# A change to a kernel

A Trainium2 kernel in Tile for eight cores. Each change is traced through the code before it is run; then its result is given, and at the end why.

## The inputs

From the reference program:

~~~python
kernel_name = 'mk_prb_d1_jaxref_r8_52eec8'
~~~

The reference program's inputs, by name, type and shape, before any split over the cores:

~~~text
L0_attn_x: bfloat16 [8, 1024, 128]
L0_attn_W_qkv: bfloat16 [128, 384]
L0_attn_W_o: bfloat16 [128, 128]
L0_ffn_centroids: bfloat16 [8, 128]
L0_ffn_ln_g: bfloat16 [8, 128]
L0_ffn_ln_b: bfloat16 [8, 128]
L0_ffn_w1: bfloat16 [8, 512, 128]
L0_ffn_b1: bfloat16 [8, 512]
L0_ffn_w2: bfloat16 [8, 128, 512]
L0_ffn_b2: bfloat16 [8, 128]
~~~

## The kernel

This version passes the check below.

~~~python
import numpy as np
import ml_dtypes
from contextlib import ExitStack
from concourse import mybir
import concourse.bass as bass
from concourse.libnrt import PhysicalAddress, get_dma_mask_from_physical, logical_to_physical_core_id
BF = mybir.dt.bfloat16
F16 = mybir.dt.float16
F32 = mybir.dt.float32
ALU = mybir.AluOpType
ACT = mybir.ActivationFunctionType
AX = mybir.AxisListType
ET = mybir.EngineType
ALLC = ("core_a", "core_b", "hbm")
EPS = 1e-5
CAP = 64
def input_shard_spec():
    return {
        "L0_attn_x": (ALLC, None, None),
        "L0_ffn_ln_g": (ALLC, None),
        "L0_ffn_ln_b": (ALLC, None),
        "L0_ffn_w1": (ALLC, None, None),
        "L0_ffn_b1": (ALLC, None),
        "L0_ffn_w2": (ALLC, None, None),
    }
def _consts():
    p = np.arange(128)
    tri = (p[:, None] < p[None, :]).astype(np.float64)
    cm = (np.arange(32)[None, :] >= (p % 32)[:, None]).astype(np.float64)
    gm = ((p % 4)[:, None] == (np.arange(32) // 8)[None, :]).astype(np.float64)
    hm = ((p % 4)[:, None] == np.arange(4)[None, :]).astype(np.float64)
    e64 = np.tile(64.0 * np.arange(8), 8)[None, :].repeat(128, 0)
    prio = np.tile(8.0 - np.arange(8), 8)[None, :].repeat(128, 0)
    return np.concatenate([tri, cm, gm, hm, e64, prio], 1).astype(ml_dtypes.bfloat16)
def kernel(tc, ins, outs):
    nc = tc.nc
    out = outs[0]
    V, S, G, T = nc.vector, nc.scalar, nc.gpsimd, nc.tensor
    c2_np = _consts()
    c2_d = nc.inline_tensor(c2_np, name="cst")
    groups = [list(range(8))]
    with ExitStack() as stack:
        sb = stack.enter_context(tc.sbuf_pool(name="sb", bufs=1))
        dp = stack.enter_context(tc.tile_pool(name="dp", bufs=1, space=bass.MemoryType.DRAM))
        psp = stack.enter_context(tc.psum_pool(name="psp", bufs=1))
        def pa(dt=F32, n=512):
            return psp.tile([128, n], dt, name="pa", tag="pa", bufs=5)
        def pf(dt=F32, n=512):
            return psp.tile([128, n], dt, name="pf", tag="pf", bufs=3)
        def sbt(shape, dt, name):
            return sb.tile(shape, dt, name=name)
        wl1 = sbt([128, 8, 512], BF, "wl1")
        wl2 = sbt([128, 8, 512], BF, "wl2")
        land = [sbt([128, 7, 2, 128], BF, f"land{k}") for k in range(4)]
        cc = stack.enter_context(tc.collective(
            replica_groups=groups, shared_outs=[wl1[:], wl2[:]] + [t[:] for t in land], sems=6))
        stack.enter_context(tc.manual_schedule(engines={ET.PE, ET.Activation, ET.DVE, ET.Pool, ET.SP}))
        x = sbt([128, 8, 128], BF, "x")
        xr = ins["L0_attn_x"][0].rearrange("(b p) d -> p b d", p=128)
        wq = sbt([128, 3, 128], BF, "wq")
        cent = sbt([8, 128], BF, "cent")
        w1 = sbt([128, 4, 128], BF, "w1")
        lg = sbt([128, 1], BF, "lg")
        lb = sbt([128, 1], BF, "lb")
        c2 = sbt([128, c2_np.shape[1]], BF, "c2")
        b1 = sbt([1, 512], BF, "b1")
        w2 = sbt([128, 512], BF, "w2")
        b2 = sbt([128, 4, 128], BF, "b2")
        xp = sbt([128, 4, 2, 128], BF, "xp")
        wo = sbt([128, 128], BF, "wo")
        S.preload_act_table_set("natural_log_exp_and_others")
        nc.sync.dma_start(out=x[:, 0:4, :], in_=xr[:, 0:4, :])
        nc.sync.dma_start(out=x[:, 4:8, :], in_=xr[:, 4:8, :])
        nc.sync.dma_start(out=wq[:], in_=ins["L0_attn_W_qkv"][:, :].rearrange("d (t n) -> d t n", t=3))
        nc.sync.dma_start(out=cent[:], in_=ins["L0_ffn_centroids"][:, :])
        nc.sync.dma_start(out=w1[:], in_=ins["L0_ffn_w1"][0].rearrange("(p c) d -> p c d", c=4))
        nc.sync.dma_start(out=lg[:], in_=ins["L0_ffn_ln_g"][:, :].rearrange("o d -> d o"))
        nc.sync.dma_start(out=lb[:], in_=ins["L0_ffn_ln_b"][:, :].rearrange("o d -> d o"))
        nc.sync.dma_start(out=c2[:], in_=c2_d[:, :])
        nc.sync.dma_start(out=b1[:], in_=ins["L0_ffn_b1"][:, :])
        nc.sync.dma_start(out=w2[:], in_=ins["L0_ffn_w2"][0])
        nc.sync.dma_start(out=wo[:], in_=ins["L0_attn_W_o"][:, :])
        b2r = ins["L0_ffn_b2"][:, :].rearrange("(q h) d -> h q d", h=2)
        for h in range(2):
            nc.sync.dma_start(out=b2[64 * h:64 * h + 64], in_=b2r[h:h + 1].broadcast_to([64, 4, 128]))
        nc.sync.dma_start(out=xp[:], in_=ins["L0_attn_x"][0].rearrange("(k p t) d -> p k t d", p=128, t=2))
        tri, cm, gm = c2[:, 0:128], c2[:, 128:160], c2[:, 160:192]
        e64, prio = c2[:, 196:260], c2[:, 260:324]
        ones = sbt([128, 128], BF, "ones")
        V.memset(ones[:], 1.0)
        ident = sbt([128, 128], BF, "ident")
        G.affine_select(out=ident[:], in_=ones[:], pattern=[[-1, 128]], compare_op=ALU.is_equal, fill=0.0, base=0, channel_multiplier=1)
        eps1 = sbt([128, 1], F32, "eps1")
        V.memset(eps1[:], EPS)
        A = sbt([128, 128], BF, "A")
        cen = sbt([128, 128], BF, "cen")
        V.tensor_scalar(cen[:], ident[:], -1.0 / 128, None, ALU.add)
        iot = sbt([128, 512], F16, "iot")
        G.iota(iot[:], pattern=[[1, 512]], base=0, channel_multiplier=0, allow_small_or_imprecise_dtypes=True)
        sidx = sbt([128, 4], F32, "sidx")
        G.iota(sidx[:], pattern=[[128, 4]], base=0, channel_multiplier=1, allow_small_or_imprecise_dtypes=True)
        vm = sbt([128, 3, 8, 128], BF, "vm")
        V.memset(vm[:, 0:2].rearrange("p j b n -> p (j b n)").bitcast(F32), 0.0)
        kx = sbt([128, 32, 4, 32], BF, "kx")
        vx = sbt([128, 32, 128], BF, "vx")
        G.memset(vx[:].rearrange("p c n -> p (c n)").bitcast(F32), 0.0)
        Sf = sbt([128, 32, 128], BF, "Sf")
        G.memset(Sf[:].rearrange("p c n -> p (c n)").bitcast(F32), 0.0)
        xT = sbt([128, 1024], BF, "xT")
        st = sbt([128, 8, 6], F32, "st")
        mv = sbt([128, 8, 2], F32, "mv")
        mu = mv[:, :, 0]
        var = mv[:, :, 1]
        wc = sbt([128, 3, 128], BF, "wc")
        wks = sbt([128, 16], F32, "wks")
        cT = sbt([128, 8], BF, "cT")
        w1t = sbt([128, 512], BF, "w1t")
        h_ps = pf()
        for _ in range(28):
            T.matmul(h_ps[:, 0:80], ones[:], ones[:, 0:80], start=True, stop=True)
        for h in range(2):
            xt_ps = pa(BF, 512)
            for b in range(4):
                T.transpose(xt_ps[:, 128 * b:128 * b + 128], x[:, 4 * h + b, :], ident[:])
            S.copy(xT[:, 512 * h:512 * h + 512], xt_ps[:])
        wk_ps = pf(F32, 128)
        T.matmul(wk_ps[:], cen[:], wq[:, 1, :].rearrange("p (g h e) -> p g e h", g=4, h=4), start=True, stop=True)
        ct_ps = pf(BF, 8)
        T.transpose(ct_ps[:], cent[:], ident[0:8, 0:8])
        wm_ps = pa(F32, 256)
        T.matmul(wm_ps[:, 0:128], cen[:], wq[:, 0, :].rearrange("p (g h e) -> p g e h", g=4, h=4), start=True, stop=True)
        T.matmul(wm_ps[:, 128:256], cen[:], wq[:, 2, :], start=True, stop=True)
        wt_ps = pf(BF, 1024)
        for c in range(4):
            T.transpose(wt_ps[:, 128 * c:128 * c + 128], w1[:, c, :], ident[:])
        def ghe(t):
            return t.rearrange("p (g e h) -> p g h e", g=4, h=4)
        for b in range(6):
            V.bn_stats(st[:, b, :], x[:, b, :])
        V.tensor_reduce(wks[:].rearrange("p (g h) -> p g h", h=4), ghe(wk_ps[:]), axis=AX.X, op=ALU.add)
        V.bn_stats(st[:, 6, :], x[:, 6, :])
        V.tensor_scalar(wks[:], wks[:], 0.125, None, ALU.mult)
        V.bn_stats(st[:, 7, :], x[:, 7, :])
        V.tensor_tensor(wc[:, 0, :].rearrange("p (g e h) -> p g e h", g=4, h=4), wk_ps[:].rearrange("p (g e h) -> p g e h", g=4, h=4),
                        wks[:].rearrange("p (g h) -> p g h", h=4).unsqueeze(2).broadcast_to([128, 4, 8, 4]), ALU.subtract)
        for b in range(8):
            V.bn_aggr(mv[:, b, :], st[:, b, :])
        S.copy(cT[:], ct_ps[:])
        S.copy(wc[:, 1:3, :].rearrange("p t n -> p (t n)"), wm_ps[:])
        S.copy(w1t[:], wt_ps[:, 0:512])
        lnv = sbt([128, 8], F32, "lnv")
        sa = sbt([128, 8, 3], F32, "sa")
        nm1, r1p, r1 = sa[:, :, 0], sa[:, :, 1], sa[:, :, 2]
        al = sbt([128, 8], F32, "al")[:]
        r1sq = sbt([128, 8], F32, "r1sq")
        S.activation(lnv[:], var, ACT.Ln, bias=eps1[:])
        S.activation(r1sq[:], lnv[:], ACT.Exp, scale=-1.0)
        lgf = sbt([128, 1], F32, "lgf")
        G.tensor_copy(lgf[:], lg[:])
        G.tensor_scalar(A[:], ident[:], lgf[:], None, ALU.mult)
        G.tensor_scalar(A[0:1, :], ones[0:1, :], lgf[0:1, :], -1.0, ALU.mult, ALU.mult)
        G.tensor_copy(A[:, 0:1], lb[:])
        hm = sbt([128, 4], F32, "hm")
        G.tensor_copy(hm[:], c2[:, 192:196])
        qT = sbt([128, 1024], BF, "qT")
        v = sbt([128, 8, 128], BF, "v")
        kn = sbt([128, 8, 128], BF, "kn")
        ssq = sbt([128, 128], F32, "ssq")
        sq = sbt([128, 1024], BF, "sq")
        kk_ps = [pa() for _ in range(2)]
        af_ps = pf(F32, 72)
        def kmm(h):
            for b in range(4):
                T.matmul(kk_ps[h][:, 128 * b:128 * b + 128], xT[:, 512 * h + 128 * b:512 * h + 128 * b + 128], wc[:, 0, :], start=True, stop=True)
            S.square(sq[:, 512 * h:512 * h + 512], kk_ps[h][:])
        v_ps = []
        def vmm(h):
            v_ps.append(pa())
            for b in range(4):
                T.matmul(v_ps[h][:, 128 * b:128 * b + 128], xT[:, 512 * h + 128 * b:512 * h + 128 * b + 128], wc[:, 2, :], start=True, stop=True)
        T.matmul(af_ps[:, 64:72], ones[:], cT[:], start=True, stop=True)
        for b in range(8):
            T.matmul(af_ps[:, 8 * b:8 * b + 8], xT[:, 128 * b:128 * b + 128], cT[:], start=True, stop=True)
        kmm(0)
        S.activation(r1, lnv[:], ACT.Exp, scale=-0.5)
        kmm(1)
        vmm(0)
        def e3(t):
            return t.rearrange("p (b e) -> p b e", e=8)
        def be(t):
            return t.unsqueeze(2).broadcast_to([128, 8, 8])
        def h3(t):
            return t.rearrange("p (b h) -> p b h", h=16)
        def bh(t):
            return t.unsqueeze(2).broadcast_to([128, 8, 16])
        vv = sbt([128, 8], F32, "vv")
        r8 = sbt([128, 8], F32, "r8")
        aff = sbt([128, 64], F32, "aff")
        tmp = sbt([128, 64], F32, "tmp")
        mx = sbt([128, 8], F32, "mx")
        eq = sbt([128, 64], F32, "eq")
        m2 = sbt([128, 8], F32, "m2")
        oh = sbt([128, 64], BF, "oh")
        lim = sbt([128, 8], F32, "lim")
        lnv2 = sbt([128, 8], F32, "lnv2")
        r12 = sbt([128, 8], F32, "r12")
        nm2 = sbt([128, 8], F32, "nm2")
        xh = sbt([128, 8, 128], BF, "xh")
        G.memset(xh[:, :, 0:1], 1.0)
        def sumsq(i):
            V.tensor_reduce(ssq[:, 16 * i:16 * i + 16].rearrange("p (g h) -> p g h", h=4), ghe(sq[:, 128 * i:128 * i + 128]), axis=AX.X, op=ALU.add)
        V.tensor_tensor(e3(tmp[:]), af_ps[:, 64:72].unsqueeze(1).broadcast_to([128, 8, 8]), be(mu), ALU.mult)
        V.tensor_tensor(vv[:], var, r1sq[:], ALU.mult)
        V.tensor_tensor(aff[:], af_ps[:, 0:64], tmp[:], ALU.subtract)
        V.tensor_scalar(r8[:], r1sq[:], 0.125, None, ALU.mult)
        V.tensor_reduce(mx[:], e3(aff[:]), axis=AX.X, op=ALU.max)
        sumsq(0)
        V.tensor_tensor(e3(eq[:]), e3(aff[:]), be(mx[:]), ALU.is_equal)
        sumsq(1)
        V.tensor_tensor(eq[:], eq[:], prio, ALU.mult)
        sumsq(2)
        S.activation(lnv2[:], vv[:], ACT.Ln, bias=eps1[:])
        V.tensor_tensor(lnv2[:], lnv2[:], lnv[:], ALU.add)
        V.tensor_reduce(m2[:], e3(eq[:]), axis=AX.X, op=ALU.max)
        V.tensor_tensor(al, mx[:], r1, ALU.mult)
        sumsq(3)
        V.tensor_tensor(e3(oh[:]), e3(eq[:]), be(m2[:]), ALU.is_equal)
        wf_ps = pf()
        T.matmul(wf_ps[:], A[:], w1t[:], start=True, stop=False)
        T.matmul(wf_ps[:], ident[0:1, :], b1[:].rearrange("o (p c) -> o c p", c=4), start=False, stop=True)
        q_ps = [pa() for _ in range(2)]
        def qmm(h):
            T.matmul(q_ps[h][:], wc[:, 1, :], xT[:, 512 * h:512 * h + 512], start=True, stop=True)
        qmm(0)
        cum_ps = pf(F32, 64)
        oh4 = oh[:].rearrange("p (g t e) -> p g t e", t=2, e=8)
        cum4 = cum_ps[:].rearrange("p (g t e) -> p g t e", t=2, e=8)
        T.matmul(cum4[:, :, 0, :], tri, oh4[:, :, 0, :], start=True, stop=False)
        T.matmul(cum4[:, :, 0, :], ones[0:1, :], e64[0:1, 0:32].rearrange("o (g e) -> o g e", e=8), start=False, stop=True)
        T.matmul(cum4[:, :, 1, :], tri, oh4[:, :, 1, :], start=True, stop=False)
        T.matmul(cum4[:, :, 1, :], ones[0:1, :], e64[0:1, 0:32].rearrange("o (g e) -> o g e", e=8), start=False, stop=False)
        T.matmul(cum4[:, :, 1, :], ones[:], oh4[:, :, 0, :], start=False, stop=True)
        sp = sbt([128, 2, 4, 3], F32, "sp")
        alp = sbt([128, 2, 4, 1], F32, "alp")
        xp2 = sbt([128, 4, 2, 128], F32, "xp2")
        def pair(src, dst, n, name):
            bounce = dp.tile([128, 8 * n], F32, name=name)
            nc.sync.dma_start(out=bounce[:], in_=src)
            br = bounce[:].rearrange("(q t) (k h s) -> h q t k s", t=2, h=2, s=n)
            def read():
                for h in range(2):
                    for t in range(2):
                        nc.sync.dma_start(out=dst[64 * h:64 * h + 64, t], in_=br[h, :, t])
            return read
        def xres(k, t, eng=S):
            sc, sh = sp[:, t, k, 1:2], sp[:, t, k, 0:1]
            if eng is S:
                S.activation(xp2[:, k, t, :], xp[:, k, t, :], ACT.Identity, bias=sh, scale=sc)
            else:
                eng.tensor_scalar(xp2[:, k, t, :], xp[:, k, t, :], sc, sh, ALU.mult, ALU.add)
        G.tensor_tensor(nm1, mu, r1, ALU.mult)
        G.tensor_scalar(r1p, r1, 1.0, None, ALU.add)
        G.tensor_scalar(nm1, nm1, -1.0, None, ALU.mult)
        G.memset(vm[:, 2].rearrange("p b n -> p (b n)").bitcast(F32), 0.0)
        G.memset(kx[:, 16:32].rearrange("p c h s -> p (c h s)").bitcast(F32), 0.0)
        sp_read = pair(sa[:].rearrange("p b s -> p (b s)"), sp, 3, "sbounce")
        sumsq(4)
        V.tensor_tensor(tmp[:], oh[:], e64, ALU.mult)
        sumsq(5)
        V.tensor_reduce(lim[:], e3(tmp[:]), axis=AX.X, op=ALU.add)
        S.copy(v[:, 0:4, :].rearrange("p b d -> p (b d)"), v_ps[0][:])
        S.activation(r12[:], lnv2[:], ACT.Exp, scale=-0.5)
        sumsq(6)
        V.tensor_scalar(lim[:], lim[:], CAP - 0.5, None, ALU.add)
        sumsq(7)
        V.scalar_tensor_tensor(nm2[:], mu, -1.0, r12[:], ALU.mult, ALU.mult)
        wp1 = sbt([128, 512], BF, "wp1")
        S.copy(wp1[:], wf_ps[:])
        cc.remote_dma_broadcast_einops(wl1[:], wp1[:], remote_sem=cc.sems[0], repeat="R p f -> S p R f")
        cc.wait_inc(cc.sems[0], 16, acquire=[wl1[:]])
        for b in range(4):
            G.tensor_scalar(xh[:, b, 1:128], x[:, b, 1:128], r12[:, b:b + 1], nm2[:, b:b + 1], ALU.mult, ALU.add)
        S.copy(qT[:, 0:512], q_ps[0][:])
        vmm(1)
        S.copy(v[:, 4:8, :].rearrange("p b d -> p (b d)"), v_ps[1][:])
        for j in range(3):
            nc.sync.dma_start(out=vm[0:32 * j + 32, j, :, :], in_=v[0:32 * j + 32, :, :])
        qmm(1)
        w2t_ps = pf(BF, 1024)
        for c in range(4):
            T.transpose(w2t_ps[:, 128 * c:128 * c + 128], w2[:, c:512:4], ident[:])
        h_ps = pf()
        for _ in range(2):
            T.matmul(h_ps[:], xT[:, 0:128], xT[:, 0:512], start=True, stop=True)
        pos = sbt([128, 8], F32, "pos")
        posh = sbt([128, 8], F16, "posh")
        ovf = sbt([128, 8], BF, "ovf")
        P = sbt([128, 8, 512], BF, "P")
        def knorm(h):
            V.tensor_tensor(
                kn[:, 4 * h:4 * h + 4, :].rearrange("p b (g e h) -> p (b g) e h", g=4, h=4),
                kk_ps[h][:].rearrange("p (x e h) -> p x e h", e=8, h=4),
                ssq[:, 64 * h:64 * h + 64].rearrange("p (x h) -> p x h", h=4).unsqueeze(2).broadcast_to([128, 16, 8, 4]), ALU.mult)
        def onehot(b, eng=V):
            eng.tensor_scalar(P[:, b, :], iot[:], pos[:, b:b + 1], None, ALU.is_equal)
        V.tensor_tensor(tmp[:], cum_ps[:], oh[:], ALU.mult)
        V.tensor_tensor(h3(ssq[:]), h3(ssq[:]), bh(r8[:]), ALU.mult)
        S.activation(ssq[:], ssq[:], ACT.Ln, bias=eps1[:])
        S.activation(ssq[:], ssq[:], ACT.Exp, scale=-0.5)
        S.activation(al, al, ACT.Exp, scale=-1.0)
        V.tensor_reduce(pos[:], e3(tmp[:]), axis=AX.X, op=ALU.add)
        V.tensor_tensor(ovf[:], pos[:], lim[:], ALU.is_ge)
        V.scalar_tensor_tensor(pos[:], ovf[:], 4096.0, pos[:], ALU.mult, ALU.add)
        for b in range(4):
            onehot(b)
        V.tensor_copy(posh[:], pos[:])
        prow = dp.tile([1, 1024], F16, name="prow")
        pb = sbt([128, 1024], F16, "pb")
        nc.sync.dma_start(out=prow[0].rearrange("(b p) -> p b", p=128), in_=posh[:])
        sp_read()
        nc.sync.dma_start(out=pb[:], in_=prow[:].broadcast_to([128, 1024]))
        V.tensor_tensor(h3(ssq[:]), h3(ssq[:]), bh(r1sq[:]), ALU.mult)
        knorm(0)
        knorm(1)
        V.tensor_scalar(al, al, 1.0, None, ALU.add)
        V.reciprocal(al, al)
        wp2 = sbt([128, 512], BF, "wp2")
        S.copy(wp2[:], w2t_ps[:, 0:512])
        for b in range(4, 8):
            G.tensor_scalar(xh[:, b, 1:128], x[:, b, 1:128], r12[:, b:b + 1], nm2[:, b:b + 1], ALU.mult, ALU.add)
        def vexp(i):
            for h in range(4):
                for j in range(4):
                    G.tensor_copy(
                        vx[32 * h:32 * h + 32].rearrange("s (b j) (g h d) -> s j b g h d", j=4, g=4, h=4)[:, j, 4 * i:4 * i + 4, :, h, :],
                        v[32 * j:32 * j + 32, 4 * i:4 * i + 4, :].rearrange("s b (g h d) -> s b g h d", g=4, h=4)[:, :, :, h, :])
        vexp(0)
        cc.remote_dma_broadcast_einops(wl2[:], wp2[:], remote_sem=cc.sems[1], repeat="R p f -> S p R f")
        cc.wait_inc(cc.sems[1], 16, acquire=[wl2[:]])
        cnt = sbt([1, 8], F32, "cnt")
        flag = sbt([1, 1], F32, "flag")
        I32 = mybir.dt.int32
        over = [None]
        def count():
            n_ps = pf(F32, 8)
            T.matmul(n_ps[0:1, :], ones[:, 0:1], ovf[:], start=True, stop=True)
            S.activation(cnt[:], n_ps[0:1, :], ACT.Copy, accum_out=flag[:])
        def load():
            over[0] = nc.values_load(flag[:].bitcast(I32), engines=[ET.PE, ET.Activation, ET.DVE],
                                     skip_runtime_bounds_check_because="only compared with zero")
        PT = sbt([128, 4, 1024], BF, "PT")
        def ptr(h, eng=V):
            for q in range(4):
                eng.tensor_scalar(PT[:, q, 512 * h:512 * h + 512], pb[:, 512 * h:512 * h + 512], sidx[:, q:q + 1], None, ALU.is_equal)
        kT = sbt([128, 1024], BF, "kT")
        def kexp(i):
            if i:
                for h in range(4):
                    nc.sync.dma_start(out=kx[h::4, 16:32, h, :], in_=kT[h::4, 512:1024].rearrange("p (c s) -> p c s", s=32))
                return
            for h in range(4):
                V.tensor_scalar(kx[:, 16 * i:16 * i + 16, h, :], kT[:, 512 * i:512 * i + 512].rearrange("p (c s) -> p c s", s=32), hm[:, h:h + 1], None, ALU.mult)
        def ktr(i):
            kt_ps = pa(BF, 512)
            for b in range(4):
                T.transpose(kt_ps[:, 128 * b:128 * b + 128], kn[:, 4 * i + b, :], ident[:])
            S.copy(kT[:, 512 * i:512 * i + 512], kt_ps[:])
        S.copy(qT[:, 512:1024], q_ps[1][:])
        xs = sbt([128, 8, 4, 64], BF, "xs")
        def dispatch(g):
            xs_ps = pf()
            for t in range(2):
                T.matmul(xs_ps[:], xh[:, 2 * g + t, :], P[:, 2 * g + t, :], start=(t == 0), stop=(t == 1))
            S.copy(xs[:, :, g, :], xs_ps[:].rearrange("p (e s) -> p e s", s=64))
        hT = sbt([128, 2, 8, 4, 128], BF, "hT")
        ys = sbt([128, 2, 2, 4, 128], BF, "ys")
        def up(i, e, eng, bank=pf):
            h_ps = bank()
            for f in range(4):
                T.matmul(h_ps[:, 128 * f:128 * f + 128], wl1[:, e, 128 * f:128 * f + 128],
                         xs[:, e, 2 * i:2 * i + 2, :].rearrange("p g s -> p (g s)"), start=True, stop=True)
            dst = hT[:, i, e, :, :].rearrange("p f s -> p (f s)")
            if eng is S:
                S.activation(dst, h_ps[:], ACT.Relu)
            else:
                V.tensor_scalar(dst, h_ps[:], 0.0, None, ALU.max)
        def down(i, g, mid=None, parts=1):
            n = 4 // parts
            y_ps = [pf(F32, 128 * n) for _ in range(parts)]
            for q in range(4):
                if mid and q == n:
                    mid()
                for f in range(4):
                    for t in range(2):
                        e = 2 * q + t
                        T.matmul(y_ps[q // n][64 * t:64 * t + 64, 128 * (q % n):128 * (q % n) + 128], hT[:, i, e, f, 64 * g:64 * g + 64],
                                 wl2[:, e, 128 * f:128 * f + 128], start=(q % n == 0 and f == 0), stop=(f == 3),
                                 tile_position=(0, 64 * t), skip_group_check=True)
            def fin(p=0):
                q = slice(n * p, n * p + n)
                V.tensor_tensor(ys[:, i, g, q, :], y_ps[p][:].rearrange("p (q d) -> p q d", q=n), b2[:, q, :], ALU.add)
            return fin
        b2w = sbt([1, 8, 128], BF, "b2w")
        nc.sync.dma_start(out=b2w[:], in_=ins["L0_ffn_b2"][:, :].unsqueeze(0))
        mk = sbt([128, 8, 8], F32, "mk")
        mp = sbt([128, 2, 4, 8], F32, "mp")
        xo = sbt([128, 256], BF, "xo")
        ho = sbt([128, 4, 256], BF, "ho")
        identf = sbt([128, 128], F32, "identf")
        def overflow():
            V.tensor_copy(identf[:], ident[:])
            V.tensor_tensor(mk[:], oh[:].rearrange("p (b e) -> p b e", e=8), be(ovf[:]), ALU.mult)
            V.tensor_tensor(mk[:], mk[:], be(al), ALU.mult)
            m_ps = pf(F32, 64)
            for t in range(2):
                for h in range(2):
                    T.matmul(m_ps[64 * h:64 * h + 64, 32 * t:32 * t + 32], identf[:, t::2], mk[:, h::2, :],
                             start=True, stop=True, tile_position=(0, 64 * h))
            V.tensor_copy(mp[:].rearrange("p t k e -> p (t k e)"), m_ps[:])
            for k in range(4):
                xo_ps = pf(BF, 256)
                for t in range(2):
                    T.transpose(xo_ps[:, 128 * t:128 * t + 128], xh[:, 2 * k + t, :], ident[:])
                S.copy(xo[:], xo_ps[:])
                for e in range(8):
                    for i in range(2):
                        o_ps = pf()
                        for f in range(2):
                            c = 256 * i + 128 * f
                            T.matmul(o_ps[:, 256 * f:256 * f + 256], wl1[:, e, c:c + 128], xo[:], start=True, stop=True)
                        S.activation(ho[:, 2 * i:2 * i + 2, :].rearrange("p f s -> p (f s)"), o_ps[:], ACT.Relu)
                    o_ps = pf(F32, 256)
                    for t in range(2):
                        T.matmul(o_ps[:, 128 * t:128 * t + 128], ones[0:1, :], b2w[0:1, e, :], start=True, stop=False)
                        for f in range(4):
                            T.matmul(o_ps[:, 128 * t:128 * t + 128], ho[:, f, t::2], wl2[:, e, 128 * f:128 * f + 128],
                                     start=False, stop=(f == 3))
                    for t in range(2):
                        base = (res if k < 2 else xp2)[:, k, t, :]
                        V.scalar_tensor_tensor(base, o_ps[:, 128 * t:128 * t + 128], mp[:, t, k, e:e + 1], base, ALU.mult, ALU.add)
        sc = sbt([128, 4, 32, 32], BF, "sc")
        sraw = sbt([128, 4, 512], BF, "sraw")
        cm3 = cm.unsqueeze(1).broadcast_to([128, 16, 32])
        def scores(h):
            s_ps = [pa() for _ in range(4)]
            for c in range(16):
                cx = 16 * h + c
                for g in range(4):
                    pr = slice(32 * g, 32 * g + 32)
                    T.matmul(s_ps[g][:, 32 * c:32 * c + 32], kx[pr, cx, :, :].rearrange("p h s -> p (h s)"),
                             qT[pr, 32 * cx:32 * cx + 32], start=True, stop=True, tile_position=(32 * g, 0))
            return s_ps
        def mask_dve(h, g, t):
            V.tensor_tensor(sc[:, g, 16 * h:16 * h + 16, :], t[g][:].rearrange("p (c t) -> p c t", t=32), cm3, ALU.mult)
        def mask_pool(h, g, t):
            S.copy(sraw[:, 2 * h + g, :], t[g][:])
            G.tensor_tensor(sc[:, g, 16 * h:16 * h + 16, :], sraw[:, 2 * h + g, :].rearrange("p (c t) -> p c t", t=32), cm3, ALU.mult)
        yT = sbt([128, 1024], BF, "yT")
        def sfill(h, g, eng):
            pr = slice(32 * g, 32 * g + 32)
            c = slice(16 * h, 16 * h + 16)
            (S.copy if eng is S else nc.sync.dma_start if eng is None else eng.tensor_copy)(Sf[pr, c, 32 * g:32 * g + 32], Sc[pr, c, :])
        def inter(h):
            y_ps = pa()
            for b in range(4):
                for j in range(4):
                    c, n = 4 * b + j, 128 if j == 0 else 32
                    cx = 16 * h + c
                    T.matmul(y_ps[:, 32 * c:32 * c + n], Sf[:, cx, :], qT[:, 32 * cx:32 * cx + n],
                             start=(c == 0), stop=False, skip_group_check=True)
            return y_ps
        def intra(h, y_ps):
            for c in range(16):
                cx = 16 * h + c
                for g in range(4):
                    T.matmul(y_ps[32 * g:32 * g + 32, 32 * c:32 * c + 32], vx[:, cx, 32 * g:32 * g + 32],
                             sc[:, g, cx, :], start=False, stop=True, tile_position=(0, 32 * g), skip_group_check=True)
            S.copy(yT[:, 512 * h:512 * h + 512], y_ps[:])
        res = sbt([128, 4, 2, 128], F32, "res")
        ot = sbt([128, 4, 2, 128], BF, "ot")
        def wout(h):
            a_ps = pa()
            for g in range(2):
                for t in range(2):
                    o = 256 * g + 128 * t
                    c = slice(512 * h + 256 * g + t, 512 * h + 256 * g + 256, 2)
                    T.matmul(a_ps[:, o:o + 128], yT[:, c], wo[:], start=True, stop=True)
            def fin(g):
                for t in range(2):
                    o, k = 256 * g + 128 * t, 2 * h + g
                    V.scalar_tensor_tensor(res[:, k, t, :], a_ps[:, o:o + 128], sp[:, t, k, 2:3], xp2[:, k, t, :], ALU.mult, ALU.add)
            return fin
        def comb(i, g):
            c_ps = pa(F32, 256)
            k = 2 * i + g
            for q in range(4):
                for t in range(2):
                    T.matmul(c_ps[:, 128 * t:128 * t + 128], PT[:, q, 256 * k + t:256 * k + 256:2], ys[:, i, g, q, :],
                             start=(q == 0 and t == 0), stop=(q == 3), skip_group_check=True)
            def fin():
                for t in range(2):
                    V.scalar_tensor_tensor(ot[:, k, t, :], c_ps[:, 128 * t:128 * t + 128], alp[:, t, k], res[:, k, t, :], ALU.mult, ALU.add)
            return fin
        dispatch(0)
        dispatch(1)
        ktr(0)
        count()
        up(0, 0, S)
        up(0, 1, S)
        up(0, 2, S)
        g_ps = [pa() for _ in range(2)]
        for h in range(2):
            gv = g_ps[h][:].rearrange("p (b j n) -> p b j n", j=4, n=32)
            for b in range(4 * h, 4 * h + 4):
                for g in range(4):
                    T.matmul(gv[32 * g:32 * g + 32, b - 4 * h, 1:4, :], kn[:, b, 32 * g:32 * g + 32],
                             vm[:, :, b, 32 * g:32 * g + 32], start=(b == 4 * h), stop=True,
                             tile_position=(0, 32 * g), skip_group_check=True)
            for b in range(4 * h + 3):
                lo = max(b + 1 - 4 * h, 0)
                for g in range(4):
                    T.matmul(gv[32 * g:32 * g + 32, lo:4, 0, :], kn[:, b, 32 * g:32 * g + 32],
                             v[:, b:b + 1, 32 * g:32 * g + 32].broadcast_to([128, 4 - lo, 32]), start=False, stop=True,
                             tile_position=(0, 32 * g), skip_group_check=True)
        onehot(4)
        onehot(5)
        kexp(0)
        ktr(1)
        Sc = sbt([128, 32, 32], BF, "Sc")
        V.memset(Sc[:, 0, :], 0.0)
        V.tensor_tensor(Sc[:, 1:16, :], g_ps[0][:, 32:512].rearrange("p (c n) -> p c n", n=32),
                        gm.unsqueeze(1).broadcast_to([128, 15, 32]), ALU.mult)
        V.tensor_tensor(Sc[:, 16:32, :], g_ps[1][:].rearrange("p (c n) -> p c n", n=32),
                        gm.unsqueeze(1).broadcast_to([128, 16, 32]), ALU.mult)
        up(0, 3, V)
        onehot(6)
        onehot(7)
        kexp(1)
        up(0, 4, S)
        up(0, 5, S)
        t0 = scores(0)
        mask_pool(0, 0, t0)
        mask_pool(0, 1, t0)
        mask_dve(0, 2, t0)
        mask_dve(0, 3, t0)
        load()
        dispatch(2)
        dispatch(3)
        for g in range(4):
            sfill(0, g, V)
        up(0, 6, S)
        up(0, 7, V)
        up(1, 0, S)
        y0 = inter(0)
        intra(0, y0)
        vexp(1)
        up(1, 1, S)
        f = down(0, 0)
        for g in range(4):
            sfill(1, g, None)
        pair(al, alp, 1, "abounce")()
        ptr(0)
        for k in range(2):
            for t in range(2):
                xres(k, t, V)
        w0 = wout(0)
        f()
        up(1, 2, S)
        up(1, 3, S)
        t1 = scores(1)
        mask_pool(1, 0, t1)
        mask_pool(1, 1, t1)
        w0(0)
        w0(1)
        f = down(0, 1)
        mask_dve(1, 2, t1)
        for t in range(2):
            xres(2, t)
        mask_dve(1, 3, t1)
        f()
        def rest():
            up(1, 4, S)
            ca = comb(0, 0)
            ca()
            y1 = inter(1)
            up(1, 5, S)
            cb = comb(0, 1)
            cb()
            up(1, 6, S)
            up(1, 7, S)
            ptr(1)
            intra(1, y1)
            for t in range(2):
                xres(3, t)
            f2 = down(1, 0)
            f2()
            w1 = wout(1)
            w1(0)
            c2 = []
            f3 = down(1, 1, mid=lambda: c2.append(comb(1, 0)), parts=2)
            f3(0)
            c2[0]()
            f3(1)
            w1(1)
            cb = comb(1, 1)
            cb()
        with tc.If(over[0] == 0, preferred_fallthrough_block=True) as cmp:
            rest()
        with cmp.Else():
            overflow()
            rest()
        outr = out.rearrange("r (k p t) d -> k p r t d", p=128, t=2)
        for arm in tc.SwitchCoreId([ET.Pool, ET.SP], n=256):
            rank = arm.logical % 8
            phys = [logical_to_physical_core_id(arm.logical - rank + r, arm.node_id_4, trn_type="TRN2") for r in range(8)]
            if rank:
                dst = PhysicalAddress.from_phys(phys[0], node_id=arm.node_id_4)
                mask = get_dma_mask_from_physical(arm.pa.phys, phys[0])
                for k in range(4):
                    cc.remote_dma(land[k][:, rank - 1], ot[:, k], remote_sem=cc.sems[2 + k],
                                  pid=dst.pnc, routing_id=dst.rid, dma_engine_mask=mask)
            else:
                inc = sum(bin(get_dma_mask_from_physical(p, phys[0])).count("1") for p in phys[1:])
                for k in range(4):
                    nc.sync.dma_start(out=outr[k, :, 0], in_=ot[:, k])
                    cc.wait_inc(cc.sems[2 + k], inc, acquire=[land[k][:]])
                    nc.sync.dma_start(out=outr[k, :, 1:8], in_=land[k][:])
~~~

## The check

Each version is built for the chip and then run in the instruction-level simulator with its race detector on. The run must end, and the outputs must be finite and agree with the reference within bounds. A version can fail by a data race, a semaphore race, a deadlock, NaN or inf, wrong values, a read of memory that it has not written, or a refusal by the build. The simulator fills memory that was never written with NaN and refuses most reads of bytes that still belong to an earlier tile. Tile gives a tile its slot at its first write; tiles of one tag take their slots in the order in which the code first writes them, while other ready work may be reordered; a deadlock over slots is found when the kernel is built.

## Change 1, to the kernel above

~~~diff
--- before.py
+++ after.py
@@ -271,7 +271,7 @@
         S.copy(v[:, 0:4, :].rearrange("p b d -> p (b d)"), v_ps[0][:])
         S.activation(r12[:], lnv2[:], ACT.Exp, scale=-0.5)
         sumsq(6)
-        V.tensor_scalar(lim[:], lim[:], CAP - 0.5, None, ALU.add)
+        V.tensor_scalar(lim[:], lim[:], 24 - 0.5, None, ALU.add)
         sumsq(7)
         V.scalar_tensor_tensor(nm2[:], mu, -1.0, r12[:], ALU.mult, ALU.mult)
         wp1 = sbt([128, 512], BF, "wp1")
@@ -563,6 +563,9 @@
         for k in range(2):
             for t in range(2):
                 xres(k, t, V)
+        for k in range(2, 4):
+            for t in range(2):
+                xres(k, t)
         w0 = wout(0)
         f()
         up(1, 2, S)
@@ -574,8 +577,6 @@
         w0(1)
         f = down(0, 1)
         mask_dve(1, 2, t1)
-        for t in range(2):
-            xres(2, t)
         mask_dve(1, 3, t1)
         f()
         def rest():
@@ -590,8 +591,6 @@
             up(1, 7, S)
             ptr(1)
             intra(1, y1)
-            for t in range(2):
-                xres(3, t)
             f2 = down(1, 0)
             f2()
             w1 = wout(1)
~~~

### Trace

1. Hunks, in order.
 - Hunk 1: the constant added to `lim` drops from 63.5 to 23.5. It touches `lim`, then `ovf`, `pos`, `P`, `posh`, `pb`, `PT`, `flag`.
 - Hunk 2: adds `xres(k, t)` for k=2,3 on Activation before `wout(0)`, writing `xp2[:, 2:4]` and reading `sp`, `xp`.
 - Hunk 3: removes `xres(2, t)` after `mask_dve(1, 2, t1)`.
 - Hunk 4: removes `xres(3, t)` from `rest()`. No tag, semaphore or shape changes.

2. Hunk 1, arithmetic. `cum_ps` holds 64e plus the token's rank in its 256-token pair. `lim` becomes 64e+23.5, so `ovf` is 1 from rank 24 on. With 256 tokens over 8 experts the mean is 32, so by pigeonhole every pair has overflow. `flag` is a positive float, its int32 view is nonzero, and the Else arm runs on every core.

3. Do overflowed tokens leak into the slots? `pos` gets +4096, at most 4096+448+255=4799. `iot` stops at 511, so their `P` rows are all zero. In fp16, values above 4096 are rounded by at most a few units, so `posh` never equals a `sidx` value (0..511) and their `PT` columns are zero. Slots 24..63 carry `xs`=0 and `ys`=b2, and no `PT` column selects them. `comb` therefore gives 0 for an overflowed token, and its whole FFN term must come from `overflow()`.

4. Overflow weights. `mk` = oh·ovf·al, where `al` is already the reciprocal of 1+exp(-x), the same values that `pair(al, alp, ...)` copies. `identf[:, t::2]` picks p=2q+t and `mk[:, h::2, :]` picks blocks 2k+h, so `m_ps[64h+q, 32t+8k+e]` is that token's weight. `mp` is viewed as (t k e), which matches `mp[:, t, k, e:e+1]`. The four `start=True` writes name disjoint columns or quadrants; a start clears bits, not data, and none accumulates later.

5. Overflow FFN at k=0, e=0. `xo` columns are 128·block+p. For i=0,1 and f=0,1, c=0,128,256,384 fills `ho[:, 0..3]` in the order `wl2[:, e, 128f]` uses. `ho[:, f, t::2]` takes columns 128h+2q+t, so output row 64h+q agrees with `mp`. In `o_ps`, t=0's chain ends before t=1's start clears the bank's bits, so its finished data stays, as the Trainium skill's PSUM page states. The b2 row comes from `b2w`, loaded before. k=3, e=7 follows the same indices.

6. Where is the sum put? For k<2 the base is `res`, written by `w0(0)` and `w0(1)` before the If. For k≥2 it is `xp2`, later read by `wout(1)`'s `fin`. Had `xres(3, t)` stayed in `rest()`, the arm would read unwritten `xp2[:, 3]` and then be overwritten. Hunk 2 writes k=2 and k=3 before the If, and hunk 4 removes the overwrite, so each element is initialised once and then accumulated.

7. Are the hoisted operands ready? `sp_read()` fills `dst[64h:64h+64, t]` for all k, and it is issued well before. `xp` is loaded at the start. `sp` depends on `sa`, built by Pool and Activation earlier in their streams, and the sync queue ahead of `sp_read()` waits only on `v` and `posh` work. Activation's extra wait thus closes no cycle. No block between the new and old places writes `xp2[:, 2:4]`.

8. Engines in the taken arm. `values_load` names PE, Activation and DVE; `overflow()` and `rest()` use only T, S and V. Removing `xres(3, t)` takes no needed wait: `w1(0)` reads `xp2[:, 2]` and `w1(1)` reads `xp2[:, 3]`, with Tile tracking the writers.

9. PSUM slots. Before the If, `f()` has drained the last `pf` tile of `down(0, 1)`. In `overflow()` each `pf` tile is read before two more are needed, so three slots turn over. The arm's text is unchanged.

10. Legality of arm operands. `scalar_tensor_tensor` has one PSUM tensor, an SBUF pointer scalar and an SBUF base, all starting at partition 0. `o_ps` of 256 or 512 fp32 fits one bank.

11. Weighing. The lower limit forces the Else arm, and the hoist supplies what that arm needs. The riskiest access is the read of `xp2[:, 3, t, :]` in `overflow()`, closed by the new `xres(k, t)` loop over `range(2, 4)`. Residual risk is an unseen rounding or branch behaviour of the seldom-used arm. Forecast: it should pass.

Verdict before the run: it passes the check (chance of passing: 88 in 100).

### Result

The version passed the check.

## Why change 1 passed

A near version read memory that it had not written, or went out of bounds:

~~~text
concourse.bass_interp.WorkerFailure: Worker process crashed during simulation: 2 (exit code 1), 3 (exit code 1), 4 (exit code 1), 5 (exit code 1), 6 (exit code 1), 7 (exit code 1), 8 (exit code 1)
Worker 2 raised RuntimeError: Attempt to read data for sbuf tensor xp2_332 (id: 68) accessed memory that's uninitialized
(The other workers' errors are in this exception's `raised`, and on stderr.)
~~~

From that version to this one:

~~~diff
--- before.py
+++ after.py
@@ -564,4 +564,7 @@
             for t in range(2):
                 xres(k, t, V)
+        for k in range(2, 4):
+            for t in range(2):
+                xres(k, t)
         w0 = wout(0)
         f()
@@ -575,6 +578,4 @@
         f = down(0, 1)
         mask_dve(1, 2, t1)
-        for t in range(2):
-            xres(2, t)
         mask_dve(1, 3, t1)
         f()
@@ -591,6 +592,4 @@
             ptr(1)
             intra(1, y1)
-            for t in range(2):
-                xres(3, t)
             f2 = down(1, 0)
             f2()
~~~

The easiest place to break is the accumulation in `overflow()`. With `24 - 0.5`, eight experts keep at most 192 of a pair's 256 tokens, so `ovf` is set, `flag` is nonzero, and the `Else` arm calls `overflow()` before `rest()`. For k of 2 and 3, `base = (res if k < 2 else xp2)[:, k, t, :]` is both read and written, so `xp2[:, 3]` needs its residual first.

The near version had the same limit but kept `xres(3, t)` inside `rest()`. Its message names `xp2_332` as uninitialized; in the code's order the only read of `xp2` ahead of its write is the `scalar_tensor_tensor` at k=3. The added loop `for k in range(2, 4)` with `xres(k, t)` now writes that slice before `tc.If`. Removing the late `xres(3, t)` matters as well: left in, it would overwrite the sum just accumulated (not run). The rule comes from the message, which refuses unwritten reads, and from the code's order.

The rest holds: overflowed tokens get `pos` plus 4096, match no `iot` or `sidx` entry, and receive their whole expert term from `overflow()` with weight `al`. The starting kernel carries the same late `xres(3, t)`. What protected it is likely that no token exceeded `CAP`, so the arm was not taken; no printed run shows this directly.

On a chip. No chip run of this version is shown, and a pass in the simulator leaves that open.

The trace in hindsight. Step 6 decided it, and step 2 made it relevant by showing that the `Else` arm must run. The near version's message names `xp2` without a slice; with the code's order it bears out step 6's unwritten `xp2[:, 3]`.

Step 7 has two false statements. "No block between the new and old places writes `xp2[:, 2:4]`": `overflow()` stands between them in the `Else` arm and accumulates into exactly those slices, as step 6 says. "waits only on `v` and `posh` work": the earlier `sbounce` write on the same queue also waits for `sa`, and the copies into `vm` wait for its memsets. Neither upsets the conclusion: the additions in `overflow()` come after the hoisted writes, and `sa` and the memsets do not depend on `xp2`.

Step 9's "The arm's text is unchanged" holds for `overflow()` only. The `Else` arm also runs `rest()`, from which hunk 4 removes `xres(3, t)`; that call used no PSUM slot, so the count of slots stands.

The result settles the doubt about the seldom-used arm: its values agree with the reference within bounds. The overwrite predicted in step 6 stays not run.

To carry over. When a changed threshold makes a conditional arm run, check each buffer that the arm accumulates into: its initial value must be written before the first accumulation and not written again after it.
